# A change to a kernel

A Trainium2 kernel in raw Bass. Each change is traced through the code before it is run; then its result is given, and at the end why.

## The inputs

From the reference program:

~~~python
kernel_name = 'mk_hybrid_d1_jaxref_r8_379b2b'
~~~

The reference program's inputs, by name, type and shape:

~~~text
L0_attn_a_x: float32 [4, 512, 128]
L0_attn_a_Wq: float32 [128, 128]
L0_attn_a_Wk: float32 [128, 128]
L0_attn_a_Wv: float32 [128, 128]
L0_attn_a_Wo: float32 [128, 128]
L0_attn_a_bo: float32 [128]
L0_attn_b_A: float32 [256, 16]
L0_attn_b_Bm: float32 [256, 16]
L0_attn_b_Cm: float32 [16, 256]
L0_attn_b_Dv: float32 [256]
L0_attn_b_W_dt: float32 [256, 1]
L0_attn_b_conv_w: float32 [256, 1, 3]
L0_attn_b_W_in: float32 [512, 128]
L0_attn_b_W_out: float32 [128, 256]
L0_ffn_Wg: float32 [8, 128]
L0_ffn_bg: float32 [8]
L0_ffn_bias: float32 [8]
L0_ffn_W1: float32 [8, 512, 128]
L0_ffn_b1: float32 [8, 512]
L0_ffn_W2: float32 [8, 128, 512]
L0_ffn_b2: float32 [8, 128]
L0_ffn_Ws1: float32 [512, 128]
L0_ffn_bs1: float32 [512]
L0_ffn_Ws2: float32 [128, 512]
L0_ffn_bs2: float32 [128]
~~~

## The kernel

This version passes the check below. Parts that the changes do not touch are left out, as marked.

~~~python
from contextlib import ExitStack
import numpy as np
import concourse.bass as bass
from concourse import mybir
ALU = mybir.AluOpType
ACT = mybir.ActivationFunctionType
AX = mybir.AxisListType
F32 = mybir.dt.float32
F16 = mybir.dt.float16
I32 = mybir.dt.int32
BF16 = mybir.dt.bfloat16
P = 128
D = 128
B = 4
L = 512
TT = L // P
# ... lines 17 to 31 left out
HP = H // 2
PAIRS = B * HP
QUADS = PAIRS // 2
MAX_UNITS = ((0, 1), (2,), (3,))
PROB_UNITS = ((0,), (1,), (2, 3))
PROB_AT = (0, L, 2 * L - P)
PROBS = sum(L - P * j for j in range(TT))
STATS_IN = {0: 2, 7: 3}
TOPS_TO = [0, 0, 0, 1, 2, 4, 5, 6, 8, 9, 10, 12, 13, 14] + [16] * (PAIRS - 13)
# ... lines 41 to 43 left out
VW = 16
VS = 2 * VW + HD + 1
HALVES = ((0, 3), (1, 2))
Q = 4
# ... lines 48 to 61 left out
SLOTS_IN = {4: (1, 0, 6), 5: (1, 6, 12), **{8 * b - 6 + i: (b, 3 * i, 3 * i + 3) for b in (2, 3) for i in range(4)}}
FILL_ROWS = 4
FILLS_FROM = 2
EARLY_FILLS = 2 * (PAIRS - FILLS_FROM) - len(SLOTS_IN)
FFN_LINKS = 7
SCAN_LINKS = 9
X_SCALE = 2.0 ** 12
TOP = 2.0 ** 14
EXPONENT = 0x7F800000
TINY = 2.0 ** -60
RING = 3
def ring_order():
    order = [("xn", 0), ("q", 0), ("k", 0), ("v", 0)]
    order += [("S", 0, u) for u in range(3)]
    order += [("xn", 1), ("S", 1, 0), ("q", 1), ("S", 1, 1), ("S", 1, 2), ("k", 1)]
    for n in range(PAIRS):
        a, p = divmod(n, HP)
        ahead = n + 2 < PAIRS
        if ahead:
            order += [("S", n + 2, 0), ("S", n + 2, 1)]
        order += [("T", n, 0)]
# ... lines 83 to 90 stand in the diff
            order += [("wo", a - 1)]
# ... lines 92 to 98 stand in the diff
ROW = 2 * D + 4
SPARE = (E + 8) * P + 2
RESULTS = SPARE + 2 * B * L
TILES_OF = B * L // P
XG, GT, HT, YT, AT_GO = 7, 3, 3, 8, 16
LAG = 3
WT = 8
WROW = 2 * F
GROUPS = (0, 4, 13, 26, NT)
EXPERTS = (0, 13, 26, NT)
IN_RANGE = "a tile's expert is a count of at most E, its rows lie below E + 1 lists"
BIAS_ROWS = 3 * E * C
S_AT = TILES_OF
ROW_AT = S_AT + NT
BASE_AT = ROW_AT + NT
ONES_AT = BASE_AT + E
MOD_AT = ONES_AT + E
PART_AT = MOD_AT + C
TOK_AT = PART_AT + 3
FILL_AT = TOK_AT + B * TT
FILLS = E + ROWS // P - E * B * L // P
GRIDS = FILL_AT + ROW // 2 + 2 * (FILLS - 1)
NEAR = 2
# ... lines 122 to 131 left out
NORMS = 8
BANKS = 8
def bank_order():
    order = []
# ... lines 136 to 146 left out
        return [("gr", 0, b), ("rt", 0, b)]
    order += [("gx", 0, 0), ("gx", 0, 1), ("gg", 0, 0), ("gx", 0, 2), ("gg", 0, 1), ("gg", 0, 2)] + of_choice(0)
    order += of_shared(0, 0) + of_choice(1) + [("gx", 0, 3), ("gg", 0, 3)] + of_choice(2) + of_shared(0, 1) + of_choice(3)
    for b in range(B):
        order += [("sd", 0, b)]
        if b + 2 < B:
            order += of_shared(0, b + 2)
        order += [("ba", 0, b)]
    order += [("wa",), ("sw",)]
    order += of_tiles(0)
    def of_scan(name, b):
        return [(name, b, c) for c in range(2)]
    def half_shared(b, half):
        return of_shared(1, b)[2 * half:2 * half + 2]
    order += [("sx", 0), ("dt", 0)] + of_scan("xc", 0) + of_scan("y", 0) + [("sx", 1)] + of_scan("xc", 1) + [("dt", 1), ("sx", 2)]
    order += [("mo", 0)] + of_scan("y", 1) + [("sx", 3), ("gx", 1, 0), ("dt", 2), ("gg", 1, 0)] + of_scan("y", 2)
    order += half_shared(0, 0) + [("mo", 1), ("gr", 1, 0)] + half_shared(0, 1) + [("rt", 1, 0)] + of_scan("xc", 2)
    order += [("gx", 1, 1), ("sd", 1, 0), ("dt", 3), ("gg", 1, 1)] + half_shared(1, 0) + [("mo", 2)] + of_scan("y", 3)
    order += [("gr", 1, 1)] + half_shared(1, 1) + [("ba", 1, 0)] + of_scan("xc", 3) + [("gx", 1, 2), ("rt", 1, 1), ("sd", 1, 1)]
    order += [("gg", 1, 2)] + half_shared(2, 0) + [("mo", 3), ("gr", 1, 2)] + half_shared(2, 1) + [("ba", 1, 1), ("gx", 1, 3)]
    order += [("rt", 1, 2), ("gg", 1, 3)] + half_shared(3, 0) + [("sd", 1, 2), ("gr", 1, 3)] + half_shared(3, 1)
# ... lines 168 to 174 stand in the diff
    if unit[0] == "xc" or unit[0] == "su" and unit[1] == 1:
        return "wide"
    if unit[0] in ("sx", "dt", "mo") or unit[0] in ("gx", "gg", "gr", "rt", "sd", "ba") and unit[1] == 1:
        return "rest"
    return "all"
def homes():
    homes, in_ring, in_bank = {}, {ring: 0 for ring in RINGS}, [0] * BANKS
    for unit in bank_order():
        ring = ring_of(unit)
        bank = RINGS[ring][in_ring[ring] % len(RINGS[ring])]
        in_ring[ring] += 1
        in_bank[bank] += 1
        homes[unit] = (bank, in_bank[bank])
    return homes
HOMES = homes()
def bank_of(unit):
    return HOMES[unit][0]
def count_of(unit):
    return HOMES[unit][1]
def hybrid_block_kernel(nc, x_in, wqkv_in, wo_in, bo_in, w1_in, b1_in, w2_in, b2_in, wg_in, gate_rows_in,
                        a_in, bm_in, cm_in, dv_in, wdt_in, conv_in, win_in, win_rows_in, wout_in, b1e_in, grids_in,
                        counts_in,
                        cos_in, sin_in, fold_in, ident_dram, neg_eye_in, mask_qk_in, mask_kq_in, out):
    with ExitStack() as ctx:
        def sb(name, shape, dt=F32):
            return ctx.enter_context(nc.sbuf_tensor(name, shape, dt))
        def sem(name):
            return ctx.enter_context(nc.semaphore(name))
        ps = ctx.enter_context(nc.psum_tensor("ps", [P, 8, 512], F32))
        wqkv = sb("wqkv", [P, 5 * D])
        wo = sb("wo", [P, D])
# ... lines 206 to 252 left out
        max_words = sb("max_words", [P, 2, 2, TT])
        max_rows = sb("max_rows", [4 * TT, 2, P], BF16)
        v_flat = sb("v_tok", [P, 2 * TT * HP * VS + VW])
        v_tok = v_flat[:, 0:2 * TT * HP * VS].rearrange("p (a t g w) -> p a t g w", a=2, t=TT, g=HP)
        fold = sb("fold", [P, Q * VW])
# ... lines 258 to 261 left out
        weighed = sb("weighed", [P, L])
        rec = sb("rec", [P, TT, Q])
# ... lines 264 to 297 left out
        def part(t, at, shape, dt=F32):
# ... lines 299 to 301 left out
            flat = t[:, at:at + size]
            return (flat if dt == F32 else flat.bitcast(dt)).rearrange(f"p ({names}) -> p {names}", **sizes)
        tile_row, weight_row, tile_expert = (weighed[:, NT * i:NT * (i + 1)].bitcast(I32) for i in range(4, 7))
        which = part(weighed, 7 * NT, [NT, C], BF16)
        expert_of, tiles_past, first_row, list_end = (weighed[:, NT * i:NT * (i + 1)] for i in range(4))
# ... lines 307 to 353 left out
        slot_full = [sem(f"slot_full{s}") for s in range(RING)]
        slot_free = [sem(f"slot_free{s}") for s in range(RING)]
# ... lines 356 to 363 left out
        core_step = sem("core_step")
# ... lines 365 to 368 left out
        bounds_ready = sem("bounds_ready")
        scales_ready = sem("scales_ready")
        high_ready = sem("high_ready")
        low_ready = sem("low_ready")
        var_ready = sem("var_ready")
        rstd_ready = sem("rstd_ready")
        xna_ready = sem("xna_ready")
        ident16_ready = sem("ident16_ready")
        warm_ready = sem("warm_ready")
        wqkv_in_place = sem("wqkv_in_place")
        q_parts = sem("q_parts")
        first_k_parts = sem("first_k_parts")
        first_step = sem("first_step")
        parts_ready = sem("parts_ready")
        heads_set = sem("heads_set")
        tables_in = sem("tables_in")
        placed = sem("placed")
        split_done = sem("split_done")
        max_turned = sem("max_turned")
        max_copied = sem("max_copied")
        max_placed = [sem(f"max_placed{i}") for i in range(2)]
# ... lines 390 to 395 stand in the diff
        late_in = sem("late_in")
        goes_to_ready = sem("goes_to_ready")
        scale_rows_ready = sem("scale_rows_ready")
        zeroed = sem("zeroed")
        weights_stored = sem("weights_stored")
        wt_loaded = [sem(f"wt_loaded{i}") for i in range(WT)]
        post_step = sem("post_step")
        xf_ready = sem("xf_ready")
        rows_ready = sem("rows_ready")
        last_high_ready = sem("last_high_ready")
        last_rows_ready = sem("last_rows_ready")
        x16_ready = sem("x16_ready")
        sel_ready = sem("sel_ready")
        route_ready = sem("route_ready")
        idx_ready = sem("idx_ready")
        scattered = [sem(f"scattered{b}") for b in range(B)]
        map_ready = sem("map_ready")
        bias_ready = sem("bias_ready")
        own_high_ready = sem("own_high_ready")
        own_low_ready = sem("own_low_ready")
        xg_loaded = [sem(f"xg_loaded{i}") for i in range(XG)]
# ... lines 417 to 439 left out
        attn_loads = [(fold, fold_in), (neg_eye, neg_eye_in), (mask_qk, mask_qk_in),
                      (mask_kq, mask_kq_in), (wo, wo_in), (bo, bo_in)]
# ... lines 442 to 455 left out
        def hid16_of(b):
            return hid16_odd if b % 2 else hid16_even
        def routeT_of(r, b):
            return routeT4[:, b] if r == 0 else routeT
        def xrow_of(r, b):
            return xrow4[:, b] if r == 0 else xrow[:, b % 2]
        def xrow_words_of(r, b):
            return xrow4_words[:, b] if r == 0 else xrow_words[:, b % 2]
        block = ctx.enter_context(nc.Block())
        def whole(t):
            return t[:] if not isinstance(t, bass.AP) else t
        def whole_row(t):
            return t.rearrange("p e f -> p (e f)" if len(t.shape) == 3 else "p e c d -> p (e c d)")
        def piece_of(t, piece):
            return whole_row(t)[:, piece * PIECE:(piece + 1) * PIECE]
        PV_BANK = 6
        Q2_BANK = 7
        def slot_of(unit):
            return TURN[unit] % RING
        def bank(unit, k=0):
# ... lines 476 to 483 stand in the diff
            sp.dma_start(ident[:], ident_dram).then_inc(ident_in, 16)
            sp.dma_start(wqkv[:], wqkv_in).then_inc(wqkv_in_place, 16)
            sp.dma_start(cos, cos_in).then_inc(tables_in, 16)
            sp.dma_start(sin, sin_in).then_inc(tables_in, 16)
            sp.dma_start(x_all[:, 1], x_dram[1]).then_inc(x_loaded[1], 16)
            for dst, src in attn_loads:
                sp.dma_start(whole(dst), src).then_inc(consts_in, 16)
            def place(b, part, k, slot):
                sp.dma_start((q1T, kT)[k][slot::HD, b % 2], parts[:, part, k, :]).then_inc(placed, 16)
            sp.wait_ge(heads_set, 2)
            for k in range(2):
                sp.wait_ge((q_parts, first_k_parts)[k], 1)
                for slot in (Q_SLOTS, K_SLOTS)[k][0]:
                    place(0, 0, k, slot)
            for part in range(1, PARTS):
                sp.wait_ge(q_parts, part + 1)
                for slot in Q_SLOTS[part]:
                    place(0, part, 0, slot)
            for b in (2, 3):
                sp.dma_start(x_all[:, b], x_dram[b]).then_inc(x_loaded[b], 16)
            for dst, src in scan_loads:
                sp.dma_start(whole(dst), src).then_inc(scan_in, 16)
            def place_max(n):
                a, p = divmod(n, HP)
                sp.wait_ge(max_copied, n + 1)
                for w in range(2):
                    sp.dma_start(q1T[MAX_AT + w::W2, a % 2, p, :].rearrange("h (t k) -> h t k", t=TT),
                                 max_rows[w::2, n % 2, :]).then_inc(max_placed[n % 2], 16)
# ... lines 512 to 515 left out
            def place_some(b, start, end):
                sp.wait_ge(heads_set, 4)
                for part, k, slot in PLACINGS[start:end]:
# ... lines 519 to 522 left out
            for n in range(PAIRS):
# ... lines 524 to 542 left out
            def tiles(r):
# ... lines 544 to 547 left out
                def weights_from(s):
                    end = min([g for g in GROUPS if g > s])
                    weights_at.extend(numbers(weight_row[0:1, s:end], E * P))
                def rows_from(s):
                    end = min([g for g in GROUPS if g > s])
                    rows_at.extend(numbers(tile_row[0:1, s:end], ROWS - P))
# ... lines 554 to 600 left out
        def _(pool):
# ... lines 602 to 611 left out
            nc.gpsimd.memset(v_tok[:, :, :, :, 2 * VW + HD:2 * VW + HD + 1], 1.0).then_inc(pads_set, 1)
# ... lines 613 to 628 left out
            def rope(a):
                for name in ("q", "k"):
                    pool.wait_ge(slot_free[slot_of((name, a))], filled((name, a)))
                plain, swapped = (qk_rows[:, :, i, :] for i in range(2))
                x, rest = (t.rearrange("p t d -> p (t d)").rearrange("p (k l) -> p k l", k=2) for t in (rope_c[:], rope_s[:]))
# ... lines 634 to 636 left out
                link(nc.gpsimd.tensor_tensor(rest, swapped, sin.unsqueeze(1).broadcast_to([P, 2, L]), ALU.mult))
                link(nc.gpsimd.tensor_tensor(x, x, rest, ALU.add))
# ... lines 639 to 641 left out
                link(nc.gpsimd.tensor_tensor(rest, x, high, ALU.subtract))
                nc.gpsimd.tensor_copy(middle, rest).then_inc(parts_ready, 1)
                pool.wait_ge(parts_ready, done + 2)
                nc.gpsimd.tensor_tensor(low, rest, middle, ALU.subtract).then_inc(parts_ready, 1)
# ... lines 646 to 678 left out
            def combine(b):
                for t in range(TT):
                    pool.wait_ge(gathered[b * TT + t], 16)
                at = 2 * (b - NEAR)
                far_link(nc.gpsimd.tensor_tensor(yg[:, b], yg[:, b], wts[:, 0, b].unsqueeze(3).broadcast_to([P, TT, 2, D]), ALU.mult), at + 1)
                far_link(nc.gpsimd.tensor_tensor(yg[:, b, :, 0, :], yg[:, b, :, 0, :], yg[:, b, :, 1, :], ALU.add), at + 2)
# ... lines 685 to 688 left out
            def bias_table():
# ... lines 690 to 692 left out
                scaled, rest = (bias_tmp[rows, i * P:(i + 1) * P] for i in range(2))
# ... lines 694 to 696 left out
                link(nc.gpsimd.tensor_tensor(rest, scaled, high, ALU.subtract))
                link(nc.gpsimd.tensor_copy(low, rest))
                link(nc.gpsimd.tensor_tensor(rest, rest, low, ALU.subtract))
                link(nc.gpsimd.tensor_scalar(rest, rest, grids[rows, PART_AT + 2:PART_AT + 3], None, ALU.mult))
                link(nc.gpsimd.tensor_scalar(scaled, low, grids[rows, PART_AT + 1:PART_AT + 2], None, ALU.mult))
                link(nc.gpsimd.tensor_tensor(rest, rest, scaled, ALU.add))
                link(nc.gpsimd.tensor_scalar(scaled, high, grids[rows, PART_AT:PART_AT + 1], None, ALU.mult))
                nc.gpsimd.tensor_tensor(bias_rows[rows, :], rest, scaled, ALU.add).then_inc(bias_ready, 1)
            def split_rows(r, b):
                g = r * B + b
                pool.wait_ge(xf_ready, TT * (g + 1))
                if r == 0:
                    pool.wait_ge(pv_made, PAIRS - 1)
# ... lines 710 to 775 left out
        def _(act):
            def take(unit):
                act.wait_ge(slot_full[slot_of(unit)], filled(unit))
                return bank(unit)
            def cast(of, part):
                nc.scalar.copy(parts[:, part, of, :], (rope_c, rope_s)[part][:].rearrange("p t d -> p (t d)")[:, of * L:(of + 1) * L]
# ... lines 782 to 791 left out
                        nc.scalar.dma_start(kT[slot::HD, 0], parts[:, part, 1, :]).then_inc(placed, 16)
            def exps(n, u):
                of = take(("T", n, u))
                if u == 0 and n >= 2:
                    act.wait_ge(pv_made, n - 1)
                size = sum(L - P * j for j in PROB_UNITS[u])
                nc.scalar.activation(probs[:, n % 2, :, PROB_AT[u]:PROB_AT[u] + size], ps[:, of:of + 2, 0:size],
                                     ACT.Exp).then_inc(slot_free[slot_of(("T", n, u))], 1)
            def take_weighed(g):
                act.wait_ge(pv_made, 2 * g + 2)
                nc.scalar.copy(weighed[:], ps[:, PV_BANK, :]).then_inc(weighed_ready, 1)
            def pre_tokens(a):
                of = take(("xn", a))
                nc.scalar.copy(xnT[:], ps[:, of, :]).then_inc(slot_free[slot_of(("xn", a))], 1)
            def far_apply(a):
                act.wait_ge(slot_full[slot_of(("xn", a - 1))], filled(("xn", a - 1)))
                act.wait_ge(far_shift, a)
                for t in range(TT):
                    nc.scalar.activation(xn[:, t, :], x_all[:, a, t, :], ACT.Identity, bias=shift[:, a, t:t + 1],
                                         scale=rstd[:, a, t:t + 1]).then_inc(xna_ready, 1)
            def copy_max(n):
# ... lines 813 to 819 stand in the diff
                    act.wait_ge(parts_ready, PARTS * (a - 1))
                nc.scalar.activation(qk_rows[:, 0].rearrange("p s l -> p (s l)"), ps[:, of:of + 2, :].rearrange("p a l -> p (a l)"),
                                     ACT.Identity, scale=1.0 / HD).then_inc(slot_free[slot_of(("q", a))], 1)
            def pre_keys(a):
                of = take(("k", a))
                if a >= 2:
                    act.wait_ge(parts_ready, PARTS * (a - 1))
                nc.scalar.copy(qk_rows[:, 1].rearrange("p s l -> p (s l)"),
                               ps[:, of:of + 2, :].rearrange("p a l -> p (a l)")).then_inc(slot_free[slot_of(("k", a))], 1)
            def pre_values(a):
                of = take(("v", a))
                for q in range(2):
                    ins = nc.scalar.copy(v_tok[:, a % 2, :, :, 2 * VW * q:2 * VW * q + HD].rearrange("p t (g h) d -> p (t g) h d", h=2),
                                         ps[:, of, :].rearrange("p (g q h d) -> p q g h d", q=2, h=2, d=HD)[:, q])
                ins.then_inc(slot_free[slot_of(("v", a))], 1)
            def post_tokens(a):
                of = take(("at", a))
                nc.scalar.copy(attT[:], ps[:, of, :]).then_inc(slot_free[slot_of(("at", a))], 1)
            def take_high_weights(k, piece):
                raw, parts, scale = ((w1_raw, w1, up_scale), (w2_raw, w2, down_scale))[k]
                if k == 0 and piece == 0:
                    act.wait_ge(scales_ready, 1)
                raw, high = piece_of(raw, piece), piece_of(parts[:, 0], piece)
                nc.scalar.activation(high, raw, ACT.Identity, scale=scale[:]).then_inc(high_ready, 1)
            act.wait_ge(warm_ready, 1)
            nc.scalar.activation(attT[:, 0:1], weighed[:, 0:1], ACT.Exp)
            pre_tokens(0)
            first_parts()
            act.wait_ge(pads_set, 3)
            pre_values(0)
            far_apply(1)
            for dst, src in ffn_loads:
                nc.scalar.dma_start(whole(dst), src).then_inc(ffn_in, 16)
            pre_tokens(1)
            copy_max(0)
            pre_queries(1)
            pre_keys(1)
            for n in range(PAIRS):
# ... lines 858 to 866 stand in the diff
                    post_tokens(a - 1)
                if n in XN_IN:
                    pre_tokens(XN_IN[n])
                if n in Q_IN:
                    pre_queries(Q_IN[n])
                if n in K_IN:
                    pre_keys(K_IN[n])
                if n in V_IN:
                    pre_values(V_IN[n])
                if n in APPLY_IN:
                    far_apply(APPLY_IN[n])
                if n >= HIGH_FROM:
                    for piece in range(PIECES_TO[n - HIGH_FROM], PIECES_TO[n - HIGH_FROM + 1]):
                        take_high_weights(piece // PIECES, piece % PIECES)
            def take2(unit):
                act.wait_ge(bank_full[bank_of(unit)], count_of(unit))
                return bank_of(unit)
            def scan_constants():
                of = take2(("wa",))
                nc.scalar.copy(wa[:], ps[0:N, of, 0:1]).then_inc(bank_free[of], 1)
                of = take2(("sw",))
                nc.scalar.copy(step_w[:], ps[:, of, 0:STEP_AT + N]).then_inc(bank_free[of], 1)
            def tokens_T(b):
# ... lines 890 to 892 left out
                nc.scalar.copy(xnT2[:, b % 2, :], ps[:, of, :]).then_inc(bank_free[of], 1)
            def tokens_T_high(b):
                of = take2(("gx", 1, b))
                act.wait_ge(x16_ready, B + b - 1)
                nc.scalar.copy(xnT2[:, b % 2, :], ps[:, of, :]).then_inc(xnT_ready, 1)
# ... lines 898 to 900 left out
                nc.scalar.copy(x16T[:, b % 2, 0, :], ps[:, of, :]).then_inc(bank_free[of], 1)
# ... lines 902 to 914 left out
            def last_rows_high():
                act.wait_ge(xf_ready, TT * 2 * B)
                act.wait_ge(scattered[B - 3], 16 * 2 * TT * 2)
                nc.scalar.copy(xrow_of(1, B - 1)[:, :, 0:D], xf_of(1, B - 1)).then_inc(last_high_ready, 1)
# ... lines 919 to 951 left out
            def route_T(r, b):
# ... lines 953 to 957 left out
                nc.scalar.copy(routeT_of(r, b), ps[0:X, of, :]).then_inc(bank_free[of], 1)
# ... lines 959 to 977 left out
            def scan_first(b):
                of = take2(("sx", b))
                nc.scalar.copy(xsT[:, b, :], ps[:, of, :]).then_inc(bank_free[of], 1)
            def scan_step(b):
# ... lines 982 to 984 left out
                nc.scalar.copy(step, ps[STEP_AT:STEP_AT + N, of, :]).then_inc(step_ready, 1)
# ... lines 986 to 1001 left out
            take_weighed(QUADS - 1)
# ... lines 1003 to 1079 left out
        def _(pe):
            def give(unit):
                if filled(unit) > 1:
                    pe.wait_ge(slot_free[slot_of(unit)], filled(unit) - 1)
                return bank(unit)
            def read_by(unit):
                pe.wait_ge(slot_free[slot_of(unit)], filled(unit))
            def pre_tokens(a):
                to = give(("xn", a))
# ... lines 1089 to 1091 left out
                mm.then_inc(slot_full[slot_of(("xn", a))], 1)
            def pre_rows(a, name):
                to = give((name, a))
                read_by(("xn", a))
                at = 2 * D * ("q", "k").index(name)
                for i in range(2):
                    mm = pe.matmul(ps[:, to + i, :], wqkv[:, at + i * D:at + (i + 1) * D], xnT[:], start=True, stop=True)
                mm.then_inc(slot_full[slot_of((name, a))], 1)
            def pre_values(a):
                to = give(("v", a))
# ... lines 1102 to 1104 left out
                mm.then_inc(slot_full[slot_of(("v", a))], 1)
            def scores(n, u):
                a, p = divmod(n, HP)
                to = give(("S", n, u))
                if u == 0 and p == 0:
                    pe.wait_ge(placed, 16 * len(PLACINGS) * (a + 1))
                o = 0
                for t in MAX_UNITS[u]:
                    keys = P * (t + 1)
                    for h in range(2):
                        rows = slice(W2 * h, W2 * h + MAX_AT)
                        pe.matmul(ps[:, to + h, o:o + keys], q1T[rows, a % 2, p, t * P:(t + 1) * P],
                                  kT[rows, a % 2, p, 0:keys], start=True, stop=False)
                    for r in range(2):
                        for h in range(2):
                            rows = slice(W2 * h, W2 * h + W2)
                            mm = pe.matmul(ps[:, to + h, o + keys - P:o + keys], neg_eye[rows, r, :], mask_qk[rows, r, :],
                                           start=False, stop=(r == 1))
                    o += keys
                mm.then_inc(slot_full[slot_of(("S", n, u))], 1)
            def turn_max(n):
# ... lines 1126 to 1132 stand in the diff
                to = give(("T", n, u))
                if n == 0 and u == 0:
                    zero_products(ps[:, to, :], 8)
                if u == 0:
                    pe.wait_ge(max_placed[n % 2], 32 * (n // 2 + 1))
                o = 0
                for j in PROB_UNITS[u]:
                    size = L - P * j
                    for h in range(2):
                        rows = slice(W2 * h, W2 * h + MAX_AT + 2)
                        pe.matmul(ps[:, to + h, o:o + size], kT[rows, a % 2, p, j * P:(j + 1) * P],
                                  q1T[rows, a % 2, p, j * P:L], start=True, stop=False)
                    for r in range(2):
                        for h in range(2):
                            rows = slice(W2 * h, W2 * h + W2)
                            mm = pe.matmul(ps[:, to + h, o:o + P], neg_eye[rows, r, :], mask_kq[rows, r, :],
                                           start=False, stop=(r == 1))
                    o += size
                mm.then_inc(slot_full[slot_of(("T", n, u))], 1)
            def weigh_values(n):
                a, p = divmod(n, HP)
                if p == 0:
                    read_by(("v", a))
                if n == 0:
                    pe.wait_ge(pv_cleared, 1)
                if n >= 2 and n % 2 == 0:
                    pe.wait_ge(weighed_ready, n // 2)
                read_by(("T", n, 2))
                at = {j: PROB_AT[u] + sum(L - P * i for i in PROB_UNITS[u] if i < j) for u in range(3) for j in PROB_UNITS[u]}
                for j in range(TT):
                    half = 0 if j in HALVES[0] else 1
                    for h in range(2):
                        group = OW * (2 * half + h)
                        at_v = (((a % 2) * TT + j) * HP + p // 2 * 2 + h) * VS + VW * (p % 2)
                        mm = pe.matmul(ps[group:group + OW, PV_BANK, j * P:L],
                                       v_flat[:, at_v:at_v + OW],
                                       probs[:, n % 2, h, at[j]:at[j] + L - P * j],
# ... lines 1170 to 1183 stand in the diff
            def project(a):
                to = give(("wo", a))
                read_by(("at", a))
                for t in range(TT):
                    mm = pe.matmul(ps[:, to, t * D:(t + 1) * D], attT[:, t * P:(t + 1) * P], wo[:], start=True, stop=True)
                mm.then_inc(slot_full[slot_of(("wo", a))], 1)
            def zero_products(to, products):
                zeros = weighed[:].bitcast(BF16)
                for _ in range(products):
                    pe.matmul(to, zeros[:, 0:P], zeros[:, 0:L], start=True, stop=True, skip_group_check=True)
            def warm_up(products):
                zero_products(ps[:, Q2_BANK, :], products)
            pe.wait_ge(warm_ready, 1)
            warm_up(4)
            pe.wait_ge(x_loaded[0], 16)
            warm_up(3)
            pe.wait_ge(ident_in, 16)
            pe.wait_ge(var_ready, 1)
            warm_up(3)
            pre_tokens(0)
            warm_up(5)
# ... lines 1205 to 1217 left out
            for u in range(3):
                scores(0, u)
            pre_tokens(1)
            scores(1, 0)
            turn_max(0)
            pre_rows(1, "q")
            scores(1, 1)
            scores(1, 2)
            pre_rows(1, "k")
            for n in range(PAIRS):
                a, p = divmod(n, HP)
                ahead = n + 2 < PAIRS
                if ahead:
                    scores(n + 2, 0)
                    scores(n + 2, 1)
                if n + 1 < PAIRS:
                    turn_max(n + 1)
                if n >= 1:
                    weigh_values(n - 1)
                scores_T(n, 0)
# ... lines 1238 to 1246 stand in the diff
                    project(a - 1)
                if n in XN_IN:
                    pre_tokens(XN_IN[n])
                if n in Q_IN:
                    pre_rows(Q_IN[n], "q")
                if n in K_IN:
                    pre_rows(K_IN[n], "k")
                if n in V_IN:
                    pre_values(V_IN[n])
            weigh_values(PAIRS - 1)
            pe.wait_ge(scan_in, 16 * len(scan_loads))
            pe.wait_ge(ffn_in, 16 * len(ffn_loads))
            pe.wait_ge(low_ready, 2 * PIECES)
            given = [0]
            def give2(unit):
                assert AT[unit] == given[0], unit
                given[0] += 1
                if count_of(unit) > 1:
                    pe.wait_ge(bank_free[bank_of(unit)], count_of(unit) - 1)
                return bank_of(unit)
# ... lines 1267 to 1270 left out
            def stay_awake(to, products):
                for _ in range(products):
                    pe.matmul(ps[:, to, :], ident_f16[:], w1[:, 0, 0, :], start=True, stop=True, skip_group_check=True)
# ... lines 1274 to 1292 left out
            def gates(r, b):
# ... lines 1294 to 1300 left out
                pe.matmul(ps[:, to, 0:TT * E], ones[:], gate_rows[:].rearrange("r t e -> r (t e)"), start=True,
                          stop=False, skip_group_check=True)
                for t in range(TT):
                    mm = pe.matmul(ps[:, to, t * E:(t + 1) * E], xnT2[:, b % 2, t * P:(t + 1) * P], wg[:], start=False,
                                   stop=True, skip_group_check=True)
                full(("gg", r, b), mm)
            def ranks(r, b):
# ... lines 1308 to 1311 left out
                pe.matmul(ps[:, to, 0:TT * E], counts[:, 0, :], flat, start=True, stop=False, skip_group_check=True)
                for k in range(TT):
                    mm = pe.matmul(ps[:, to, (k + 1) * E:(TT + 1) * E], counts[:, 1, :], flat[:, 0:(TT - k) * E],
                                   start=False, stop=(k == TT - 1), skip_group_check=True)
# ... lines 1316 to 1343 left out
            def own_outputs(r, b):
                to = give2(("ba", r, b))
                read2(("rt", r, b))
                for t in range(TT):
                    pe.matmul(ps[:, to, t * D:(t + 1) * D], routeT_of(r, b)[:, t * P:(t + 1) * P], b2[:], start=(t == 0), stop=False,
                              skip_group_check=True)
                read2(("sd", r, b))
                for t in range(TT):
                    mm = pe.matmul(ps[:, to, t * D:(t + 1) * D], ownT[:, t * P:(t + 1) * P], ident[:], start=False, stop=True,
                                   skip_group_check=True)
                full(("ba", r, b), mm)
            def experts_of(s, end):
                return list(nc.values_load_multi_w_load_instructions(tile_expert[0:1, s:end], engines=[mybir.EngineType.PE], min_val=0, max_val=E,
                                                                     skip_runtime_bounds_check_because=IN_RANGE)[1])
            def tiles(r, expert):
# ... lines 1359 to 1378 left out
                def up(s):
                    n = r * NT + s
                    to = give2(("up", r, s))
                    pe.matmul(ps[:, to, :], bias_rows[0:BIAS_ROWS, :], which[0:BIAS_ROWS, s, :].unsqueeze(2).broadcast_to([BIAS_ROWS, C, P]),
                              start=True, stop=False, skip_group_check=True)
                    pe.wait_ge(wt_loaded[s % WT], 16 * (r * len(range(s % WT, NT, WT)) + s // WT + 1))
                    read2(("tr", r, s))
                    for c in range(C):
                        for w, v in PRODUCTS:
                            mm = pe.matmul(ps[:, to, c * P:(c + 1) * P], w1t[:, s % WT, w, c * P:(c + 1) * P], xgT[:, n % GT, v, :], start=False, stop=(v == 1), skip_group_check=True)
# ... lines 1389 to 1391 left out
                def down(s):
# ... lines 1393 to 1398 left out
                    for c in range(C):
                        parts = w2[:, :, bass.ds(expert[s], 1), c, :].rearrange("p w o d -> p w (o d)")
                        pe.matmul(halves, hid16_t[:, n % HT, 0, c * P:(c + 1) * P], parts, start=(c == 0), stop=False, skip_group_check=True)
                        mm = pe.matmul(halves[:, 0, :], hid16_t[:, n % HT, 1, c * P:(c + 1) * P], parts[:, 0, :], start=False,
                                       stop=(c == C - 1), skip_group_check=True)
# ... lines 1404 to 1445 left out
            def scan_direct(b):
                pe.wait_ge(win_dv_ready, 1)
                for c in range(2):
                    to = give2(("y", b, c))
                    read2(("sx", b))
                    pe.matmul(ps[:, to, :], win_dv[:, c * P:(c + 1) * P], xsT[:, b, :], start=True, stop=False, skip_group_check=True)
            def scan_outputs(b):
                pe.wait_ge(state_ready, b + 1)
                for c in range(2):
                    mm = pe.matmul(ps[:, bank_of(("y", b, c)), :], cm[:, c * P:(c + 1) * P], state[:, b % 2, :], start=False, stop=True,
                                   skip_group_check=True)
                    full(("y", b, c), mm)
            def scan_project_back(b):
                to = give2(("mo", b))
                stay_awake(to, 3)
                for c in (1, 0):
                    read2(("y", b, c))
                    for t in range(TT):
                        mm = pe.matmul(ps[:, to, t * D:(t + 1) * D], z_of(b)[:, c, t * P:(t + 1) * P], wout[:, c, :],
                                       start=(c == 1 and t == 0), stop=(c == 0), skip_group_check=True)
                full(("mo", b), mm)
            def choice(b):
                ranks(0, b)
                route_T(0, b)
            pe.wait_ge(max_copied, PAIRS)
            for u in range(3):
                read_by(("T", PAIRS - 1, u))
            tokens_T(0, 0)
            weighed_T(QUADS - 1)
            tokens_T(0, 1)
            gates(0, 0)
            post_tokens(B - 1)
            tokens_T(0, 2)
# ... lines 1479 to 1485 stand in the diff
            read_by(("wo", B - 1))
            route_T(0, 0)
            shared_up(0, 0)
            choice(1)
            tokens_T(0, 3)
            gates(0, 3)
            choice(2)
            shared_up(0, 1)
            choice(3)
            first_experts = []
            for b in range(B):
                shared_down(0, b)
                if b + 2 < B:
                    shared_up(0, b + 2)
                if b >= B - 2:
                    pe.wait_ge(map_ready, 1)
                    first_experts.extend(experts_of(EXPERTS[b - 2], EXPERTS[b - 1]))
                own_outputs(0, b)
            scan_constants()
            tiles(0, first_experts)
# ... lines 1506 to 1564 left out
        def _(dve):
# ... lines 1566 to 1575 left out
            def take(unit):
                dve.wait_ge(slot_full[slot_of(unit)], filled(unit))
                return bank(unit)
            measured = [0]
            def norm_stats(src, link, scale=1.0, of_tiles=False, minus=False):
                at = measured[0] % NORMS
# ... lines 1582 to 1590 left out
                nc.vector.tensor_scalar(mean[:, at], mean_sum[:], -0.5 if minus else 0.5, None, ALU.mult)
                link(nc.vector.scalar_tensor_tensor(mean_dif[:], mean_dif[:], 0.25 / scale ** 2, mean_dif[:], ALU.mult, ALU.mult))
                nc.vector.scalar_tensor_tensor(var_eps[:, at], sq_sum[:], 1.0 / (D * scale ** 2), mean_dif[:], ALU.mult,
# ... lines 1594 to 1599 left out
            def rope_first():
                x, rest = (t.rearrange("p t d -> p (t d)").rearrange("p (k l) -> p k l", k=2) for t in (rope_c[:], rope_s[:]))
                ready = (q_parts, first_k_parts)
                for k, name in enumerate(("q", "k")):
                    of = take((name, 0))
                    scale = (1.0 / HD, 1.0)[k]
                    nc.vector.scalar_tensor_tensor(x[:, k], ps[:, of, :], scale, cos, ALU.mult, ALU.mult)
                    nc.vector.scalar_tensor_tensor(rest[:, k], ps[:, of + 1, :], scale, sin, ALU.mult, ALU.mult
                                                   ).then_inc(slot_free[slot_of((name, 0))], 1)
                    dve.wait_ge(slot_free[slot_of((name, 0))], filled((name, 0)))
                    nc.vector.tensor_tensor(x[:, k], x[:, k], rest[:, k], ALU.add).then_inc(first_step, 1)
                for k in range(2):
                    dve.wait_ge(ready[k], 1)
                    nc.vector.tensor_tensor(rest[:, k], x[:, k], parts[:, 0, k, :], ALU.subtract).then_inc(first_step, 1)
                for k in range(2):
                    dve.wait_ge(ready[k], 2)
                    nc.vector.tensor_tensor(parts[:, 2, k, :], rest[:, k], parts[:, 1, k, :], ALU.subtract).then_inc(ready[k], 1)
            def row_max(n, u):
                a, p = divmod(n, HP)
                of, o = take(("S", n, u)), 0
                for t in MAX_UNITS[u]:
                    keys = P * (t + 1)
                    ins = nc.vector.tensor_reduce(max_words[:, n % 2, :, t], ps[:, of:of + 2, o:o + keys],
                                                  AX.X, ALU.max)
                    o += keys
                ins.then_inc(slot_free[slot_of(("S", n, u))], 1)
            def split_max(n):
                for u in range(3):
                    dve.wait_ge(slot_free[slot_of(("S", n, u))], filled(("S", n, u)))
                halves = max_words[:, n % 2].bitcast(BF16).rearrange("p h (t w) -> p h t w", w=2)
# ... lines 1630 to 1643 stand in the diff
                nc.vector.tensor_tensor(x_all[:, a].rearrange("p t d -> p (t d)"), ps[:, of, :],
                                        x_all[:, a].rearrange("p t d -> p (t d)"),
                                        ALU.add).then_inc(slot_free[slot_of(("wo", a))], 1)
            steps = [0]
            def prep(ins):
                steps[0] += 1
                ins.then_inc(prep_step, 1)
                dve.wait_ge(prep_step, steps[0])
            def find_tops(k, piece):
                n = k * PIECES + piece
                if n == 0:
                    dve.wait_ge(ffn_in, 16 * len(ffn_loads))
                nc.vector.tensor_reduce(tops_part[:, n:n + 1], piece_of((w1_raw, w2_raw)[k], piece), AX.X, ALU.max,
                                        apply_absolute_value=True).then_inc(tops_part_ready, 1)
            def join_tops():
                dve.wait_ge(tops_part_ready, 2 * PIECES)
                nc.vector.tensor_reduce(tops[:, 0:2], tops_part[:].rearrange("p (k n) -> p k n", k=2), AX.X, ALU.max)
                nc.vector.tensor_reduce(tops[:, 2:3], b1[:], AX.X, ALU.max,
                                        apply_absolute_value=True).then_inc(tops_found, 1)
            def take_low_weights(k, piece):
                raw, parts, scale = ((w1_raw, w1, up_scale), (w2_raw, w2, down_scale))[k]
# ... lines 1665 to 1698 left out
            nc.vector.memset(weighed[:], 0.0).then_inc(warm_ready, 1)
# ... lines 1700 to 1715 left out
            for n in range(PAIRS):
                a, p = divmod(n, HP)
                ahead = n + 2 < PAIRS
# ... lines 1719 to 1941 left out
            divide(QUADS - 1)
# ... lines 1943 to 1946 left out
            dve.wait_ge(slot_free[slot_of(("wo", B - 1))], filled(("wo", B - 1)))
# ... lines 1948 to 2014 left out
def shape_constants():
# ... lines 2016 to 2038 left out
    return {
        "grids": grids, "counts": np.stack([later, np.ones((P, P))], 1).astype(mybir.dt.np(BF16)),
        "cos": table(cos), "sin": table(sin),
        "fold": np.tile(np.eye(Q * VW, dtype=np.float32).reshape(2, 2, VW, Q * VW).transpose(1, 0, 2, 3).reshape(Q * VW, Q * VW), (2, 1)),
# ... lines 2043 to 2050 left out
def kernel(**inputs):
# ... lines 2052 to 2058 left out
    arrays = {
# ... lines 2060 to 2062 left out
        "wo": a["L0_attn_a_Wo"].T,
# ... lines 2064 to 2092 left out
~~~

## The check

Each version is built for the chip and then run in the instruction-level simulator with its race detector on. The run must end, and the outputs must be finite and agree with the reference within bounds. A version can fail by a data race, a semaphore race, a deadlock, NaN or inf, wrong values, a read of memory that it has not written, or a refusal by the build. The simulator fills memory that was never written with NaN and refuses most reads of bytes that still belong to an earlier tile. The race detector takes semaphore waits and drains, with what follows from them, as order. Queue order serves between TensorE's matmuls and transposes, except in the row-tile case below; on another engine it does not order a compute instruction's write after an earlier compute instruction's read, whatever the distance. It also counts as data races, when nothing orders them, two engines on one PSUM bank and 32-partition quadrant, reads included; two matmuls from different row tiles of one tiling mode into one bank and quadrant; and two Pool instructions in which different Q7 cores both read or both write the same 16 partitions, the cores being counted from each operand's start partition. A wait on an engine's compute instruction covers its earlier compute instructions. Most reads of SBUF or PSUM bytes last written under another tensor's name are refused, padding included.

## Change 1, to the kernel above

~~~diff
--- before.py
+++ after.py
@@ -83,8 +83,6 @@
         if ahead:
             order += [("S", n + 2, 2)]
         order += [("T", n, 1), ("T", n, 2)]
-        if n >= 2 and n % 2 == 0:
-            order += [("w", n // 2 - 1)]
         if a >= 1 and p == 1:
             order += [("at", a - 1)]
         if a >= 1 and p == 2:
@@ -92,7 +90,7 @@
         for name, steps in (("xn", XN_IN), ("q", Q_IN), ("k", K_IN), ("v", V_IN)):
             if n in steps:
                 order += [(name, steps[n])]
-    return order + [("w", QUADS - 1), ("at", B - 1), ("wo", B - 1)]
+    return order + [("at", B - 1), ("wo", B - 1)]
 TURN = {unit: i for i, unit in enumerate(ring_order())}
 NT = 2 * B * L // P + E - 1
 ROWS = 17 * 1024
@@ -168,7 +166,7 @@
     order += [("ba", 1, 2), ("rt", 1, 3), ("sd", 1, 3), ("ba", 1, 3)]
     return order + list(of_tiles(1))
 AT = {unit: i for i, unit in enumerate(bank_order())}
-RINGS = {"all": (7, 1, 3, 5, 6, 2, 4, 0), "y": (0, 1), "wide": (2, 3, 4), "rest": (5, 6, 7)}
+RINGS = {"all": (1, 3, 5, 7, 6, 0, 2, 4), "y": (0, 1), "wide": (2, 3, 4), "rest": (5, 6, 7)}
 def ring_of(unit):
     if unit[0] == "y":
         return "y"
@@ -390,6 +388,8 @@
         pv_cleared = sem("pv_cleared")
         pv_made = sem("pv_made")
         weighed_ready = sem("weighed_ready")
+        sums_full = sem("sums_full")
+        sums_free = sem("sums_free")
         bias_added = sem("bias_added")
         bank_full = [sem(f"bank_full{i}") for i in range(BANKS)]
         bank_free = [sem(f"bank_free{i}") for i in range(BANKS)]
@@ -476,8 +476,10 @@
             return 2 * slot_of(unit) + k
         def filled(unit):
             return TURN[unit] // RING + 1
-        def half_bank(n):
-            return ps[:, Q2_BANK, (n % 2) * (L // 2):(n % 2 + 1) * (L // 2)].bitcast(BF16)
+        def max_columns(n):
+            return ps[0:4 * TT, Q2_BANK, (n % 2) * (P // 2):(n % 2 + 1) * (P // 2)].bitcast(BF16)
+        def sums_at(start, end):
+            return ps[:, Q2_BANK, L // 2 + start:L // 2 + end]
         @block.sync
         def _(sp):
             sp.dma_start(x_all[:, 0], x_dram[0]).then_inc(x_loaded[0], 16)
@@ -813,7 +815,7 @@
                 act.wait_ge(max_turned, n + 1)
                 if n >= 2:
                     act.wait_ge(max_placed[n % 2], 32 * (n // 2))
-                nc.scalar.copy(max_rows[:, n % 2, :], half_bank(n)[0:4 * TT, 0:P]).then_inc(max_copied, 1)
+                nc.scalar.copy(max_rows[:, n % 2, :], max_columns(n)).then_inc(max_copied, 1)
             def pre_queries(a):
                 of = take(("q", a))
                 if a >= 2:
@@ -858,9 +860,9 @@
                 a, p = divmod(n, HP)
                 if n + 1 < PAIRS:
                     copy_max(n + 1)
-                exps(n, 0)
                 if n >= 2 and n % 2 == 0:
                     take_weighed(n // 2 - 1)
+                exps(n, 0)
                 exps(n, 1)
                 exps(n, 2)
                 if a >= 1 and p == 1:
@@ -1126,7 +1128,9 @@
                 pe.wait_ge(split_done, n + 1)
                 if n >= 2:
                     pe.wait_ge(max_copied, n - 1)
-                pe.transpose(half_bank(n)[0:4 * TT, 0:P], max_words[:, n % 2].bitcast(BF16).rearrange("p h k -> p (h k)"),
+                if n >= 4:
+                    pe.wait_ge(sums_free, (n - 2) // 2)
+                pe.transpose(max_columns(n), max_words[:, n % 2].bitcast(BF16).rearrange("p h k -> p (h k)"),
                              ident16[:]).then_inc(max_turned, 1)
             def scores_T(n, u):
                 a, p = divmod(n, HP)
@@ -1170,14 +1174,17 @@
                                        start=(p % 2 == 0 and j == HALVES[half][0]), stop=(j == HALVES[half][1]), skip_group_check=True)
                 mm.then_inc(pv_made, 1)
             def weighed_T(g):
-                to = give(("w", g))
+                if g >= 1:
+                    pe.wait_ge(sums_free, g)
+                pe.wait_ge(max_copied, min(2 * g + 4, PAIRS))
                 pe.wait_ge(weighed_ready, g + 1)
                 for t in range(TT):
-                    mm = pe.matmul(ps[:, to, t * Q * VW:(t + 1) * Q * VW], weighed[:, t * P:(t + 1) * P], fold[:], start=True, stop=True)
-                mm.then_inc(slot_full[slot_of(("w", g))], 1)
+                    mm = pe.matmul(sums_at(t * Q * VW, (t + 1) * Q * VW), weighed[:, t * P:(t + 1) * P], fold[:], start=True, stop=True,
+                                   skip_group_check=True)
+                mm.then_inc(sums_full, 1)
             def post_tokens(a):
                 to = give(("at", a))
-                read_by(("w", 4 * a + 3))
+                pe.wait_ge(sums_free, 4 * a + 4)
                 for t in range(TT):
                     mm = pe.transpose(ps[:, to, t * P:(t + 1) * P], att[:, t, :], ident[:])
                 mm.then_inc(slot_full[slot_of(("at", a))], 1)
@@ -1238,9 +1245,9 @@
                 if ahead:
                     scores(n + 2, 2)
                 scores_T(n, 1)
-                scores_T(n, 2)
                 if n >= 2 and n % 2 == 0:
                     weighed_T(n // 2 - 1)
+                scores_T(n, 2)
                 if a >= 1 and p == 1:
                     post_tokens(a - 1)
                 if a >= 1 and p == 2:
@@ -1479,7 +1486,7 @@
             pe.wait_ge(weighed_ready, QUADS)
             gates(0, 1)
             project(B - 1)
-            read_by(("w", QUADS - 1))
+            pe.wait_ge(sums_free, QUADS)
             gates(0, 2)
             read_by(("at", B - 1))
             ranks(0, 0)
@@ -1630,14 +1637,14 @@
                 nc.vector.tensor_tensor(halves[:, :, :, 0], max_words[:, n % 2], halves[:, :, :, 1], ALU.subtract).then_inc(split_done, 1)
             def divide(g):
                 a, q = divmod(g, 4)
-                of = take(("w", g))
+                dve.wait_ge(sums_full, g + 1)
                 if q == 0 and a >= 1:
                     dve.wait_ge(slot_full[slot_of(("at", a - 1))], filled(("at", a - 1)))
-                sums = ps[:, of, 0:TT * Q * VW].rearrange("p (t h w) -> p t h w", t=TT, h=Q)
+                sums = sums_at(0, TT * Q * VW).rearrange("p (t h w) -> p t h w", t=TT, h=Q)
                 core_link(nc.vector.reciprocal(rec[:], sums[:, :, :, HD]))
                 nc.vector.tensor_tensor(att[:, :, Q * q * HD:Q * (q + 1) * HD].rearrange("p t (h d) -> p t h d", h=Q),
                                         sums[:, :, :, 0:HD], rec[:].unsqueeze(3).broadcast_to([P, TT, Q, HD]),
-                                        ALU.mult).then_inc(slot_free[slot_of(("w", g))], 1)
+                                        ALU.mult).then_inc(sums_free, 1)
             def attention_post(a):
                 of = take(("wo", a))
                 dve.wait_ge(bias_added, a + 1)
~~~

### Trace

1. Hunks in order.
 - `ring_order`: all sixteen "w" units leave the three-slot ring, in the loop and at the tail.
 - `RINGS["all"]` becomes (1, 3, 5, 7, 6, 0, 2, 4).
 - Two new semaphores, `sums_full` and `sums_free`.
 - `half_bank` becomes `max_columns` (bank 7, partitions 0–15, words 0–63 or 64–127). `sums_at` addresses bank 7, words 256 and up.
 - `copy_max` reads `max_columns`.
 - ScalarE: `take_weighed` moves ahead of `exps(n, 0)`.
 - `turn_max` gains a wait on `sums_free`.
 - `weighed_T` writes bank 7 with new waits and increments `sums_full`. `post_tokens` waits on `sums_free`.
 - TensorE: `weighed_T` moves ahead of `scores_T(n, 2)`.
 - Tail: `sums_free` replaces `read_by(("w", QUADS - 1))`.
 - `divide` reads bank 7 and increments `sums_free`.

2. Sizes. `post_tokens` uses four quads per batch, so HP = 8, PAIRS = 32, QUADS = 16. Sums take 4 × 4 × 16 = 256 words, 256–511; the max columns end at 127. A 128-wide bf16 row is 64 words, starting at word 0 or 64. The Trainium skill says a 2-byte transpose writes whole words in pairs; unit step, even length and aligned starts put each element at its own address. No bytes overlap, so only bank sharing and order remain.

3. Does `turn_max(n)` write bank 7 while ScalarE reads the previous columns? Its own wait, `max_copied >= n - 1`, covers copies 0..n-2 only. Copy n-1 can come from the ring. Before `turn_max(n)`, TensorE gives S(n+1,0) and S(n+1,1). Removing "w" leaves T(n-2,1), T(n-2,2), S(n+1,0), S(n+1,1) when there are no extras, so S(n+1,1) waits for T(n-2,1), freed by `exps(n-2, 1)`. ScalarE runs `copy_max(n-1)` earlier in that same trip, so it is covered. Extras only push T(n-2,1) further back, so some give still waits for it. First trip: `turn_max(1)` follows k1, whose predecessor three back is q1; `pre_queries(1)` frees q1 after `copy_max(0)`. Covered.

4. Does `weighed_T(g)` in trip n = 2g+2 meet a ScalarE read of bank 7? It waits `max_copied >= 2g+4`, so copies through n+1 are finished, and `turn_max(n+1)` is the last transpose issued. For g = 0, copies 0..3; for g = 14, the value is 32; for g = 15, min(34, 32) = 32. Closed by `pe.wait_ge(max_copied, min(2 * g + 4, PAIRS))`.

5. Does a later transpose meet `divide(g)`'s reads? The first transpose after `weighed_T(g)` is m = 2g+4 in trip n+1, which waits (m-2)//2 = g+1 on `sums_free`. m = 4 waits 1, after `weighed_T(0)` in trip 2. m = 5 waits 1 and m = 6 waits 2, after `weighed_T(1)` in trip 4. m = 3 precedes `weighed_T(0)` and needs nothing. m = 30 waits 14 and m = 31 waits 14, before `weighed_T(14)` in trip 30. `copy_max(m)` waits `max_turned`, so it too follows the divide. No VectorE and ScalarE reads of bank 7 can coincide.

6. `weighed_T(g)` against `divide(g-1)`: `sums_free >= g` holds it back. `divide(g)` waits `sums_full >= g+1`. Each semaphore has one incrementing engine and rising thresholds. The same loop orders rewriting `rec` in `divide(g+1)` after the multiply that read it, through `sums_free` and `sums_full`. Each matmul starts and stops its own columns, so clearing the bank's bits loses no partial sum.

7. Is `weighed` overwritten while TensorE reads it, now that `take_weighed(g)` no longer follows `exps(n, 0)`? It waits `pv_made >= 2g+2`. That increment belongs to `weigh_values(2g+1)` in trip 2g+2, issued after `weighed_T(g-1)` in trip 2g; the skill says matmuls complete in program order. `weigh_values(2g+2)` waits `weighed_ready >= g+1` before restarting bank 6. Both directions are held.

8. Cycles. In trip n, TensorE reaches `weigh_values(n-1)` without needing `take_weighed`, so ScalarE's early wait resolves; `weighed_T` then needs only `copy_max(n+1)` and `take_weighed`, both at the head of the ScalarE trip. `turn_max(n+2)` needs `divide(g)`. The place of `divide` in the VectorE loop is left out. Before the change, the give of T(n+1,0) already needed that divide at the latest. Only `turn_max(n+2)` and `weigh_values(n)` lie between the two points, and no printed VectorE wait ahead of the divide hangs on them. S(n+3,0) and S(n+3,1) are still issued first. For the ring itself, even trips now have the spacing that odd trips without extras have: S(n+3,1) after T(n,1), T(n+1,0) after T(n,2), all freed by ScalarE's current trip. No cycle shows.

9. `post_tokens(a)`: in trip 8a+9 it waits `sums_free >= 4a+4`, and `weighed_T(4a+3)` ran in trip 8a+8. For a = 3 it waits 16, after the tail's `weighed_T(15)`. Right batch.

10. Tail banks. Units: 16 of xn/q/k/v, 96 S, 96 T, 4 at, 4 wo: 216. T(31,0), T(31,1), T(31,2), at3, wo3 are turns 211–215, slots 1, 2, 0, 1, 2. So at3 uses bank 2 and wo3 bank 4. The new ring gives gx00→1, gx01→3, gg00→5, gx02→7, gg01→6, gg02→0, gr00→2, rt00→4. Banks 1, 3, 5, 0 are free after the three `read_by(("T", PAIRS - 1, u))`. Bank 7 follows `post_tokens(3)`, which waited `sums_free` 16. Bank 6 follows `weighed_ready` 16. Bank 2 follows `read_by(("at", B - 1))`; bank 4 follows `read_by(("wo", B - 1))`. Every first tenant has its wait.

11. Later tenants: `homes()` recomputes banks and counts, and `give2` waits for `count_of - 1` frees, so reuse stays ordered. Where "all" hands over to "y", "wide" and "rest", a bank's previous tenant may differ from before; part of those readers is left out, so that release order cannot be followed fully. No printed line fixes a bank number apart from 6 and 7.

12. Operands: VectorE's multiply takes one PSUM input and `rec` from SBUF. The fold product writes fp32 [128, 64] inside one bank. All 256 words are written before the divide reads them. These are legal and initialised.

13. Weighing. The riskiest access is VectorE reading the sums in bank 7 beside the max transposes; `pe.wait_ge(sums_free, (n - 2) // 2)` closes it on one side and `divide`'s wait on `sums_full` on the other. The remaining doubt is a hang from left-out VectorE order or the changed bank handover. The forecast is a pass.

Verdict before the run: it passes the check (chance of passing: 87 in 100).

### Result

The version passed the check. It also gave the right result on a Trainium2 chip.

## Why change 1 passed

A near version failed with a data race:

~~~text
PsumBankConflict: PSUM bank conflict (core 0): PE WRITE(ps) and the earlier DVE READ(ps) both use PSUM bank 7, partitions 0-31, and nothing orders them: the earlier instruction is DVE instruction #76 and engine PE is only synchronized with DVE instructions through #74.
Prior Instruction I-11901 : DVE TensorTensor wait:S[core_step]>=1 out=[dt.float32@att_set:[[512, 128], [128, 4], [1, 32]]] in=[dt.float32@ps_set+3840:[[4096, 128], [16, 16], [1, 8]], dt.float32@rec_set:[[16, 128], [1, 16], [0, 8]]] op=AluOpType.mult  update:S[sums_free]++1
[cut]
~~~

From that version to this one:

~~~diff
--- before.py
+++ after.py
@@ -167,5 +167,5 @@
     return order + list(of_tiles(1))
 AT = {unit: i for i, unit in enumerate(bank_order())}
-RINGS = {"all": (1, 3, 5, 7, 6, 2, 4, 0), "y": (0, 1), "wide": (2, 3, 4), "rest": (5, 6, 7)}
+RINGS = {"all": (1, 3, 5, 7, 6, 0, 2, 4), "y": (0, 1), "wide": (2, 3, 4), "rest": (5, 6, 7)}
 def ring_of(unit):
     if unit[0] == "y":
@@ -1129,4 +1129,6 @@
                 if n >= 2:
                     pe.wait_ge(max_copied, n - 1)
+                if n >= 4:
+                    pe.wait_ge(sums_free, (n - 2) // 2)
                 pe.transpose(max_columns(n), max_words[:, n % 2].bitcast(BF16).rearrange("p h k -> p (h k)"),
                              ident16[:]).then_inc(max_turned, 1)
@@ -1175,4 +1177,5 @@
                 if g >= 1:
                     pe.wait_ge(sums_free, g)
+                pe.wait_ge(max_copied, min(2 * g + 4, PAIRS))
                 pe.wait_ge(weighed_ready, g + 1)
                 for t in range(TT):
~~~

The easiest break is bank 7, which now holds both the max transposes (words 0 to 127, partitions 0 to 15) and the weighted sums (words 256 to 511). The words are disjoint. The deciding rule comes from the check, and the Trainium skill's PSUM page agrees: two engines on one bank and 32-partition quadrant conflict whatever the address. VectorE's reads in `divide` must therefore finish before the next transpose.

`pe.wait_ge(sums_free, (n - 2) // 2)` in `turn_max` does that. The first transpose after `weighed_T(g)` is 2g+4, and it waits for g+1.

The near version lacks that wait. Its message names `divide`'s multiply: it reads `ps_set+3840`, which is 7 × 512 + 256, and updates `sums_free`. `S[core_step]>=1` points to the first divide. The TensorE write is cut off, but "partitions 0-31" fits the 16-row transpose, likely `turn_max(4)`. `weighed_T(1)` writes all 128 partitions and already waited on `sums_free`. PE was synchronized with DVE only through #74, short of #76.

The trace in hindsight. The forecast was right, and step 5 decided it: transposes 4, 6 and 30 wait for 1, 2 and 14, as recounted.

Step 3 is false at one end: "Before `turn_max(n)`, TensorE gives S(n+1,0) and S(n+1,1)". For n = 31, trip 30 has no S units, since 30 + 2 is not below 32. Copy 30 is covered there by the give of T(29,2). It waits for T(29,0), three turns back, which `exps(29, 0)` frees after `copy_max(30)`.

Step 8's "even trips now have the spacing that odd trips without extras have" is also too wide. In trips 10, 18 and 26 a "wo" unit, which VectorE frees, still follows T(n,2), and no S units follow trip 30. Those "wo" units stood there before the change too.

Step 8 rested on the left-out VectorE loop and step 11 on left-out readers at the bank handover. The pass settles both in the simulator; the right result on a chip shows that run did not hang.

To carry over. When a result moves into a PSUM bank that another engine pair already uses, check each later TensorE write to that bank and quadrant for a wait on the last read of the moved result, even if the words are disjoint; try the final trips too, where guarded units drop out.
